# A change to a kernel

A Trainium2 kernel in raw Bass. Each change is traced through the code before it is run; then its result is given, and at the end why.

## The inputs

From the reference program:

~~~python
kernel_name = 'mk_xattn_ffn_d2_seqx_r4_d4caa7'
~~~

The reference program's inputs, by name, type and shape:

~~~text
x: float32 [32, 112, 256]
ctx_1024: float32 [32, 375, 256]
L0_xattn_Wk: float32 [256, 256]
L0_xattn_Wv: float32 [256, 256]
L0_xattn_bv: float32 [256]
L0_xattn_Wq: float32 [256, 256]
L0_xattn_bq: float32 [256]
L0_xattn_Wo: float32 [256, 256]
L0_xattn_bo: float32 [256]
L0_ffn_gate_kernel: float32 [256, 16]
L0_ffn_gate_bias: float32 [16]
L0_ffn_w_gate: float32 [16, 256, 128]
L0_ffn_w_up: float32 [16, 256, 128]
L0_ffn_w_down: float32 [16, 128, 256]
L0_ffn_sw_gate: float32 [256, 256]
L0_ffn_sw_up: float32 [256, 256]
L0_ffn_sw_down: float32 [256, 256]
L1_xattn_Wq: float32 [256, 256]
L1_xattn_bq: float32 [256]
L1_xattn_Wk: float32 [256, 256]
L1_xattn_bk: float32 [256]
L1_xattn_Wv: float32 [256, 256]
L1_xattn_bv: float32 [256]
L1_xattn_Wo: float32 [256, 256]
L1_xattn_bo: float32 [256]
L1_ffn_ew: float32 [6, 3]
L1_ffn_act_w: float32 [6]
L1_ffn_We: float32 [20, 256, 256]
L1_ffn_be: float32 [20, 256]
L1_ffn_Wq: float32 [6, 256, 256]
L1_ffn_Wk: float32 [6, 256, 256]
L1_ffn_Wv: float32 [6, 256, 256]
L1_ffn_Wo: float32 [6, 256, 256]
L1_ffn_ln_g: float32 [256]
L1_ffn_ln_b: float32 [256]
~~~

## The kernel

This version passes the check below. Parts that the changes do not touch are left out, as marked.

~~~python
from contextlib import ExitStack
import concourse.bass as bass
import numpy as np
from concourse import mybir
ALU = mybir.AluOpType
ACT = mybir.ActivationFunctionType
AX = mybir.AxisListType.X
F32 = mybir.dt.float32
I32 = mybir.dt.int32
P = 128
B, S, D = 32, 112, 256
SC = 375
NT, CT = 3, 125
NB = 4
T = NB * S
G = B // NB
DC = D // P
E, M = 16, 128
NG, GE = 4, 4
XH, XD = 16, 16
NODES, PREV = 6, 5
FH, FD = 8, 32
STRIPS = 4
L0_EPS, DAG_EPS = 1e-5, 1e-6
MASKED = -1e30
DAG = []
_at = 0
for _c in range(NODES):
# ... lines 29 to 36 stand in the diff
    with ExitStack() as ctx:
        def sb(name, shape, dt=F32):
            return ctx.enter_context(nc.sbuf_tensor(name, shape, dt))
        def sem(name):
# ... lines 41 to 52 stand in the diff
        f_kk = sb("f_kk", [P, NODES, DC, D])
        f_vv = sb("f_vv", [P, NODES, DC, D])
        f_wo = sb("f_wo", [P, NODES, DC, D])
        ident = sb("ident", [P, P])
        causal = sb("causal", [S, S])
        earlier = sb("earlier", [S, E * E])
        later_n = sb("later_n", [S, E])
        gbias = sb("gbias", [S, E])
        bias0 = sb("bias0", [S, D])
        bo1 = sb("bo1", [S, D])
        ln_g = sb("ln_g", [S, D])
        ln_b = sb("ln_b", [S, D])
        half_mask = sb("half_mask", [P, 2])
# ... lines 66 to 78 stand in the diff
            n = int(np.prod(shape))
            v = arena[:, at[0]:at[0] + n]
            at[0] += n
            assert at[0] <= ARENA, at[0]
            names = "abcd"[:len(shape)]
# ... lines 84 to 93 stand in the diff
        shared_at = at[0]
        pr0 = cut(NB, SC)
        qT, oT = cut(DC, T), cut(DC, T)
        pT0 = cut(2, NT * S)
        at[0] = shared_at
        sig, choice = cut(NB, E), cut(NB, E)
        pmax, padd = cut(NB * NG, 2), cut(NB * NG, 2)
        gscore = cut(NB * NG)
        gless, glink = cut(NB, NG * NG), cut(NB, NG * NG)
        grank, gback = cut(NB, NG), cut(NB, NG)
        rank, back = cut(NB, E), cut(NB, E)
        comb, csum = cut(NB, E), cut(NB)
        less = cut(NB, E * E)
        combT = cut(T)
        th, inter = cut(2, T), cut(2, T)
# ... lines 109 to 125 stand in the diff
        RING = 8
        nmax, nbias = sb("nmax", [S, RING, NB]), sb("nbias", [S, RING, NB])
        rsum, rinv = sb("rsum", [S, RING, NB]), sb("rinv", [S, RING, NB])
        setup_loaded = sem("setup_loaded")
        fused = sem("fused")
        fused_copied = sem("fused_copied")
        loaded = sem("loaded")
        inputs_used = sem("inputs_used")
# ... lines 134 to 137 left out
        q_ps, q_ready = sem("q_ps"), sem("q_ready")
        s_ps, max_ready = sem("s_ps"), sem("max_ready")
        masked = sem("masked")
        exp_done = sem("exp_done")
        t_ps, t_copied = sem("t_ps"), sem("t_copied")
        o_ps, o_ready = sem("o_ps"), sem("o_ready")
# ... lines 144 to 150 left out
        k_ps, k_ready = sem("k_ps"), sem("k_ready")
        v_ps, v_ready, v_zero = sem("v_ps"), sem("v_ready"), sem("v_zero")
        e_ps, e_ready = sem("e_ps"), sem("e_ready")
        rinv_ready, normed = sem("rinv_ready"), sem("normed")
        node_ready = sem("node_ready")
        fin_ps = sem("fin_ps")
        result = sem("result")
        stored = sem("stored")
        go_pe, go_act, go_dve, go_pool = sem("go_pe"), sem("go_act"), sem("go_dve"), sem("go_pool")
        per_iteration = [
            setup_loaded, fused, fused_copied, loaded, inputs_used, vec, norm_ready, turned, xnT_ready,
            q_ps, q_ready, s_ps, max_ready, masked, exp_done, t_ps, t_copied, o_ps, o_ready, out_ps,
            bias_added, logit_ps, sig_ready, comb_ready, combT_ps, combT_ready, gu_ps, th_ready, h1_done,
            h2_done, cb_ps, inter_ready, down_ps, k_ps, k_ready, v_ps, v_ready, v_zero, e_ps, e_ready,
            rinv_ready, normed, node_ready, fin_ps, result, stored,
# ... lines 166 to 183 stand in the diff
                n[0] += 16
                sp.dma_start(dst, src).then_inc(setup_loaded, 16)
            load(wq0[:], rows(a["L0_xattn_Wq"]))
            load(wk0[:], rows(a["L0_xattn_Wk"]))
            load(wv0[:], rows(a["L0_xattn_Wv"]))
            load(wo0[:], rows(a["L0_xattn_WoT"]))
            for i in range(NODES):
                load(weT[:, i], rows(a["L1_ffn_WeT"][DAG[i][1][1]]))
                load(weT[:, NODES + i], rows(a["L1_ffn_WeT"][DAG[i][2][1]]))
                load(f_edge[:, i], rows(a["L1_ffn_We"][DAG[i][0][1]]))
                load(wkv[:, i], rows(a["L1_ffn_Wk"][i]))
                load(wkv[:, NODES + i], rows(a["L1_ffn_Wv"][i]))
                load(f_wq[:, i], rows(a["L1_ffn_Wq"][i]))
                load(f_wo[:, i], rows(a["L1_ffn_Wo"][i]))
            load(x_wq[:], rows(a["L1_xattn_WqT"]))
            load(x_wk[:], rows(a["L1_xattn_WkT"]))
            load(x_wv[:], rows(a["L1_xattn_WvT"]))
            load(x_wo[:], rows(a["L1_xattn_WoT"]))
            load(gatek[:], rows(a["L0_ffn_gate_kernel"]))
# ... lines 203 to 229 left out
            sp.wait_ge(setup_loaded, n[0])
            counts["setup"] = n[0]
            def load_group(g):
                sp.dma_start(xg[0:S], a["x"][bass.ds(g * T, T), :].rearrange("(b s) d -> s b d", s=S)).then_inc(loaded, 16)
                for b in range(NB):
                    sp.dma_start(ctxg[0:CT, b], a["ctx"][bass.ds((g * NB + b) * SC, SC), :].rearrange(
                        "(t p) d -> p t d", p=CT)).then_inc(loaded, 16)
                sp.dma_start(ctxT[:], a["ctxT"][:, bass.ds(g * NB * SC, NB * SC)].rearrange(
                    "(c p) s -> p c s", p=P)).then_inc(loaded, 16)
            def store_group(g, dst, src):
                sp.wait_ge(result, 2)
                sp.dma_start(dst[bass.ds(g * T, T), :].rearrange("(b s) d -> s b d", s=S), src[0:S]).then_inc(stored, 16)
                sp.wait_ge(stored, 16)
            LOADS = 16 * (2 + NB)
            sp.wait_ge(result, 1)
            load_group(0)
            sp.wait_ge(loaded, LOADS)
            release()
            with sp.Fori(0, G - 1) as g:
                sp.wait_ge(inputs_used, 1)
                load_group(g + 1)
                store_group(g, x2_dram, xn)
                sp.wait_ge(loaded, LOADS)
                release()
            store_group(G - 1, x2_dram, xn)
            def load_group2(g):
                sp.dma_start(yg[0:S], x2_dram[bass.ds(g * T, T), :].rearrange("(b s) d -> s b d", s=S)).then_inc(loaded, 16)
                for c in range(DC):
# ... lines 258 to 270 stand in the diff
        def _(pe):
            mm = nc.tensor.matmul
            pe.wait_ge(setup_loaded, counts["setup"])
            jobs = [(wq0, wk0), (wv0, wo0)] + [(weT[:, i], wkv[:, i]) for i in range(2 * NODES)]
            for i, (lhsT, rhs) in enumerate(jobs):
                if i >= 8:
                    pe.wait_ge(fused_copied, i - 7)
                for o in range(DC):
                    for c in range(DC):
                        last = mm(bank[i % 8][:, o * D:(o + 1) * D], lhsT[:, c, o * P:(o + 1) * P], rhs[:, c, :],
# ... lines 281 to 284 left out
            for o in range(DC):
                for c in range(DC):
                    mm(bank[i % 8][:, o:o + 1], wk0[:, c, o * P:(o + 1) * P], raw_bq0[:, c:c + 1],
                       start=(c == 0), stop=(c == DC - 1))
            for k in range(2 * NODES):
# ... lines 290 to 300 left out
            def go():
                pe.wait_ge(go_pe, 1)
                pe.sem_clear(go_pe)
            def turn(k):
                for b in range(NB):
                    pe.wait_ge(norm_ready, NB * k + b + 1)
                    for c in range(DC):
                        src = (xn if phase == 1 else yn)[0:S, b, c * P:(c + 1) * P]
                        last = nc.tensor.transpose(bank[c][:, b * S:(b + 1) * S], src, ident[0:S, 0:S])
                last.then_inc(turned, 1)
            def project(bank0, w, xT, done):
                for o in range(DC):
                    for c in range(DC):
                        last = mm(bank[bank0 + o][:, 0:T], w[:, c, o * P:(o + 1) * P], xT[:, c, :],
                                  start=(c == 0), stop=(c == DC - 1))
                    last.then_inc(done, 1)
            def project_tokens(bank0, xT, w, done):
                for b in range(NB):
                    for c in range(DC):
                        last = mm(bank[bank0 + b // 2][0:S, (b % 2) * D:(b % 2 + 1) * D],
                                  xT[:, c, b * S:(b + 1) * S], w[:, c, :], start=(c == 0), stop=(c == DC - 1))
                    if b % 2:
                        last.then_inc(done, 1)
            phase = 1
            with pe.Fori(0, G):
# ... lines 326 to 329 left out
                pe.wait_ge(q_ready, DC)
                for b in range(NB):
# ... lines 332 to 334 left out
                    last.then_inc(s_ps, 1)
                for i in range(NB + 1):
                    if i < NB:
                        pe.wait_ge(exp_done, i + 1)
                        if i >= 2:
                            pe.wait_ge(t_copied, i - 1)
# ... lines 341 to 343 left out
                        last.then_inc(t_ps, 1)
                    if i >= 1:
                        b = i - 1
                        pe.wait_ge(t_copied, b + 1)
# ... lines 348 to 351 left out
                        last.then_inc(o_ps, 1)
# ... lines 353 to 361 left out
                for k in range(E + 3):
                    if k < E + 2:
# ... lines 364 to 367 left out
                        for w, bk in ((w_gate, 4), (w_up, 6)):
                            for c in range(DC):
                                last = mm(bank[bk + k % 2][:, 0:T], w[:, k, c, :], xnT[:, c, :],
                                          start=(c == 0), stop=(c == DC - 1))
                        last.then_inc(gu_ps, 1)
                    if k == 1:
                        pe.wait_ge(comb_ready, 1)
                        for b in range(NB):
                            last = nc.tensor.transpose(bank[3][0:E, b * S:(b + 1) * S], comb[0:S, b, :], ident[0:S, 0:S])
                        last.then_inc(combT_ps, 1)
                    if 2 <= k < E + 2:
# ... lines 379 to 381 left out
                        mm(bank[2 + k % 2][:, 0:T], ident[0:E, k - 2:k - 1].to_broadcast([E, P]), combT[0:E, :],
                           start=True, stop=True).then_inc(cb_ps, 1)
                    if k >= 1:
                        pe.wait_ge(inter_ready, k)
                        for b in range(NB):
                            last = mm(bank[b // 2][0:S, (b % 2) * D:(b % 2 + 1) * D],
# ... lines 388 to 455 stand in the diff
                for b in range(NB):
                    for c in range(DC):
                        last = nc.tensor.transpose(bank[2 + b // 2][0:S, (b % 2) * D + c * P:(b % 2) * D + (c + 1) * P],
                                                   node[NODES][:, c, b * S:(b + 1) * S], ident[:, :])
                    if b % 2:
                        last.then_inc(fin_ps, 1)
        @block.scalar
        def _(act):
            def go():
                act.wait_ge(go_act, 1)
                act.sem_clear(go_act)
            def take_turned(k, dst):
                act.wait_ge(turned, k + 1)
                for c in range(DC):
                    nc.scalar.activation(dst[:, c, :], bank[c][:, 0:T], ACT.Identity).then_inc(xnT_ready, 1)
            with act.Fori(0, G):
                go()
                take_turned(0, xnT)
                for o in range(DC):
                    act.wait_ge(q_ps, o + 1)
                    nc.scalar.activation(qT[:, o, :], bank[2 + o][:, 0:T], ACT.Identity,
                                         bias=bq0[:, o:o + 1]).then_inc(q_ready, 1)
                for b in range(NB):
                    act.wait_ge(max_ready, b + 1)
                    nc.scalar.activation(pr0[0:S, b, :], bank[4 + b][0:S, 0:SC], ACT.Exp, bias=nbias[:, 0, b:b + 1],
                                         scale=float(D) ** -0.5, accum_out=rsum[:, 0, b:b + 1]).then_inc(exp_done, 1)
                act.wait_ge(o_ps, NB)
                for c in range(DC):
                    nc.scalar.activation(oT[:, c, :], bank[2 + c][:, 0:T], ACT.Identity).then_inc(o_ready, 1)
                take_turned(1, xnT)
                act.wait_ge(logit_ps, 1)
                nc.scalar.activation(sig[0:S], bank[2][0:S, 0:NB * E].rearrange("p (b e) -> p b e", b=NB),
                                     ACT.Tanh, scale=0.5).then_inc(sig_ready, 1)
                for k in range(E + 2):
                    act.wait_ge(gu_ps, k + 1)
                    if k >= 2:
# ... lines 492 to 541 stand in the diff
            chain = [0]
            def link(ins):
                chain[0] += 1
                ins.then_inc(vec, 1)
                dve.wait_ge(vec, chain[0])
            def go():
                dve.wait_ge(go_dve, 1)
                dve.sem_clear(go_dve)
                chain[0] = 0
            def layernorm(dst, src, eps, k):
                if k:
                    dve.wait_ge(norm_ready, NB * k)
                for b in range(NB):
                    last = V.bn_stats(stats[:, b, :], src[0:S, b, :])
                link(last)
                for b in range(NB):
                    last = V.bn_aggr(mv[:, b, :], stats[:, b, :])
                link(last)
                link(V.tensor_scalar(rs_v[:], mv[:, :, 1], eps, None, ALU.add))
                link(V.tensor_single_scalar(rs_y[:].bitcast(I32), rs_v[:].bitcast(I32), 1, ALU.arith_shift_right))
                link(V.tensor_scalar(rs_y[:].bitcast(I32), rs_y[:].bitcast(I32), -1.0, float(0x5F3759DF), ALU.mult, ALU.add))
                for _ in range(4):
                    link(V.tensor_tensor(rs_t[:], rs_v[:], rs_y[:], ALU.mult))
                    link(V.scalar_tensor_tensor(rs_t[:], rs_t[:], -0.5, rs_y[:], ALU.mult, ALU.mult))
                    link(V.scalar_tensor_tensor(rs_y[:], rs_t[:], 1.5, rs_y[:], ALU.add, ALU.mult))
                for b in range(NB):
                    V.tensor_scalar(dst[0:S, b, :], src[0:S, b, :], mv[:, b, 0:1], rs_y[:, b:b + 1],
# ... lines 569 to 575 stand in the diff
                dve.wait_ge(fused, i + 1)
                V.tensor_copy(dst, bank[i % 8][:, :].rearrange("p (c n) -> p c n", c=DC)).then_inc(fused_copied, 1)
            i = len(dsts)
            dve.wait_ge(fused, i + 1)
            V.tensor_copy(bq0[:], bank[i % 8][:, 0:DC])
            for k in range(2):
                last = V.tensor_tensor(be_kv[:, k], bank[i % 8][:, 2 + k * NODES * DC:2 + (k + 1) * NODES * DC].rearrange(
                    "p (n c) -> p n c", c=DC), ewc[:, :, 1 + k:2 + k].to_broadcast([P, NODES, DC]), ALU.mult)
            last.then_inc(fused_copied, 1)
            dve.wait_ge(fused, i + 2)
            V.tensor_tensor(bias0[:], bank[(i + 1) % 8][0:S, 0:D], bias0[:], ALU.add).then_inc(result, 1)
            def route():
                s64 = choice[0:S]
                link(V.tensor_scalar(s64, sig[0:S], 0.5, 0.5, ALU.mult, ALU.add))
                link(V.tensor_tensor(s64, s64, gbias[:].unsqueeze(1).to_broadcast([S, NB, E]), ALU.add))
                quads = s64.rearrange("p b (g h w) -> p (b g) h w", g=NG, h=2)
                V.tensor_tensor(pmax[0:S], quads[:, :, :, 0], quads[:, :, :, 1], ALU.max)
                link(V.tensor_tensor(padd[0:S], quads[:, :, :, 0], quads[:, :, :, 1], ALU.add))
                link(V.tensor_tensor(gscore[0:S], pmax[0:S, :, 0], pmax[0:S, :, 1], ALU.add))
# ... lines 595 to 621 left out
                V.scalar_tensor_tensor(comb[0:S], comb[0:S], 2.5, csum[0:S].unsqueeze(2).to_broadcast([S, NB, E]),
                                       ALU.mult, ALU.mult).then_inc(comb_ready, 1)
            with dve.Fori(0, G):
                go()
                layernorm(xn, xg, L0_EPS, 0)
                for b in range(NB):
                    dve.wait_ge(s_ps, b + 1)
                    link(V.tensor_reduce(nmax[:, 0, b:b + 1], bank[4 + b][0:S, 0:SC], axis=AX, op=ALU.max))
                    V.tensor_scalar(nbias[:, 0, b:b + 1], nmax[:, 0, b:b + 1], -float(D) ** -0.5, None,
                                    ALU.mult).then_inc(max_ready, 1)
                for b in range(NB):
                    dve.wait_ge(t_ps, b + 1)
                    if b >= 2:
                        dve.wait_ge(o_ps, b - 1)
                    V.tensor_copy(pT0[0:CT, b % 2, :], bank[b % 2][0:CT, 0:NT * S]).then_inc(t_copied, 1)
                dve.wait_ge(exp_done, NB)
# ... lines 638 to 643 left out
                last.then_inc(inputs_used, 1)
                dve.wait_ge(inputs_used, 1)
# ... lines 646 to 648 left out
                for k in range(E + 2):
# ... lines 650 to 652 left out
                    V.scalar_tensor_tensor(h1[:, k % 2, :], th[:, k % 2, :], 1.0, bank[4 + k % 2][:, 0:T],
                                           ALU.add, ALU.mult).then_inc(h1_done, 1)
# ... lines 655 to 657 left out
                    if k < 2:
                        V.scalar_tensor_tensor(inter[:, k % 2, :], h1[:, k % 2, :], 0.5, bank[6 + k % 2][:, 0:T],
                                               ALU.mult, ALU.mult).then_inc(inter_ready, 1)
                    else:
                        V.scalar_tensor_tensor(h2[:, k % 2, :], h1[:, k % 2, :], 0.5, bank[6 + k % 2][:, 0:T],
                                               ALU.mult, ALU.mult).then_inc(h2_done, 1)
                        dve.wait_ge(h2_done, k - 1)
                        dve.wait_ge(cb_ps, k - 1)
                        V.tensor_tensor(inter[:, k % 2, :], h2[:, k % 2, :], bank[2 + k % 2][:, 0:T], ALU.mult).then_inc(inter_ready, 1)
                    if k == 0:
                        dve.wait_ge(combT_ps, 1)
                        V.tensor_copy(combT[0:E, :], bank[3][0:E, 0:T]).then_inc(combT_ready, 1)
                dve.wait_ge(down_ps, E + 2)
# ... lines 671 to 711 stand in the diff
                    dve.wait_ge(v_ps, h + 1)
                    for par in range(2):
# ... lines 714 to 747 stand in the diff
                V.tensor_tensor(x3[0:S], yn[0:S], x3[0:S], ALU.add).then_inc(result, 2)
        @block.gpsimd
        def _(pool):
            def go():
                pool.wait_ge(go_pool, 1)
                pool.sem_clear(go_pool)
            def rows_add(dst, src, bias, done):
                nc.gpsimd.tensor_tensor(dst[0:S], src[0:S], bias[:].unsqueeze(1).to_broadcast([S, NB, D]),
                                        ALU.add).then_inc(done, 1)
# ... lines 757 to 762 stand in the diff
                rows_add(x3, yg, bo1, bias_added)
                for n, *_ in X + [s for f in F for s in f]:
                    if n == len(X):
                        pool.wait_ge(norm_ready, 2 * NB)
                        rows_add(x3, x3, ln_b, bias_added)
                    pool.wait_ge(rinv_ready, n + 1)
# ... lines 769 to 777 stand in the diff
    f = {k: np.asarray(v) for k, v in inputs.items()}
    def t(w):
        return np.swapaxes(w, -1, -2)
    def col(b):
        return t(b.reshape(*b.shape[:-1], DC, P))
    x = f["x"].reshape(B * S, D)
    ctx = f["ctx_1024"].reshape(B * SC, D)
# ... lines 785 to 790 left out
    for name in ("L0_xattn_Wo", "L1_xattn_Wq", "L1_xattn_Wk", "L1_xattn_Wv", "L1_xattn_Wo", "L1_ffn_We"):
        arrays[name + "T"] = t(f[name])
    for name in ("L0_xattn_bq", "L0_xattn_bv", "L1_xattn_bq", "L1_xattn_bk", "L1_xattn_bv"):
        arrays[name] = col(f[name])
    arrays["L1_ffn_beT"] = col(f["L1_ffn_be"])
    i = np.arange(E)
# ... lines 797 to 809 left out
~~~

## The check

Each version is built for the chip and then run in the instruction-level simulator with its race detector on. The run must end, and the outputs must be finite and agree with the reference within bounds. A version can fail by a data race, a semaphore race, a deadlock, NaN or inf, wrong values, a read of memory that it has not written, or a refusal by the build. The simulator fills memory that was never written with NaN and refuses most reads of bytes that still belong to an earlier tile.

## Change 1, to the kernel above

~~~diff
--- before.py
+++ after.py
@@ -29,8 +29,8 @@
     _n = min(_c + 1, PREV)
     DAG.append(((_c - 1, _at + _n - 1), (_c - _n, _at), (_c - _n + _n // 2, _at + _n // 2)))
     _at += _n
-X_SETS = [(c, par, j) for c in range(DC) for par in range(2) for j in range(STRIPS)]
-F_SETS = [(c, 0, j) for c in range(DC) for j in range(STRIPS)]
+X_SETS = [(c, b, par) for c in range(DC) for b in range(NB) for par in range(2)]
+F_SETS = [(c, b, 0) for c in range(DC) for b in range(NB)]
 def rows(ap):
     return ap.rearrange("(c p) n -> p c n", p=P)
 def build(nc, a, out):
@@ -41,12 +41,6 @@
             return ctx.enter_context(nc.semaphore(name))
         bank = [ctx.enter_context(nc.psum_tensor(f"bank{i}", [P, 512], F32)) for i in range(8)]
         x2_dram = nc.dram_tensor("x2_scratch", [B * S, D], F32, kind="Internal").ap()
-        score0 = sb("score0", [P, DC, D])
-        value0 = sb("value0", [P, DC, D])
-        gatek = sb("gatek", [P, DC, E])
-        w_gate = sb("w_gate", [P, E + 2, DC, M])
-        w_up = sb("w_up", [P, E + 2, DC, M])
-        w_down = sb("w_down", [P, E + 2, D])
         x_wq, x_wk, x_wv, x_wo = (sb(f"x_w{n}", [P, DC, D]) for n in "qkvo")
         f_edge = sb("f_edge", [P, NODES, DC, D])
         f_wq = sb("f_wq", [P, NODES, DC, D])
@@ -66,13 +60,13 @@
         bq0 = sb("bq0", [P, DC])
         raw_bq0, raw_bv0 = sb("raw_bq0", [P, DC]), sb("raw_bv0", [P, DC])
         bq1, bk1, bv1 = sb("bq1", [P, DC]), sb("bk1", [P, DC]), sb("bv1", [P, DC])
-        bk1_half = sb("bk1_half", [P, 2, DC])
+        bq1_half = sb("bq1_half", [P, 2, DC])
         ewc = sb("ewc", [P, NODES, 3])
         actw = sb("actw", [P, NODES])
         be_in = sb("be_in", [P, 3, NODES, DC])
         be_q = sb("be_q", [P, NODES, DC])
         be_kv = sb("be_kv", [P, 2, NODES, DC])
-        ARENA = 19000
+        ARENA = 33800
         arena = sb("arena", [P, ARENA])
         at = [0]
         def cut(*shape):
@@ -84,10 +78,17 @@
             if len(shape) == 1:
                 return v
             return v.rearrange(f"p ({' '.join(names)}) -> p {' '.join(names)}", **dict(zip(names, shape)))
+        score0 = cut(DC, D)
+        value0 = cut(DC, D)
+        gatek = cut(DC, E)
+        w_gate = cut(E + 2, DC, M)
+        w_up = cut(E + 2, DC, M)
+        w_down = cut(E + 2, D)
+        tiles_at = at[0]
         wk0, wq0, wv0, wo0 = cut(DC, D), cut(DC, D), cut(DC, D), cut(DC, D)
         weT = cut(2 * NODES, DC, D)
         wkv = cut(2 * NODES, DC, D)
-        at[0] = 0
+        at[0] = tiles_at
         xg, xn, x1, xb = cut(NB, D), cut(NB, D), cut(NB, D), cut(NB, D)
         xnT = cut(DC, T)
         ctxg, ctxT = cut(NB, NT, D), cut(DC, NB * SC)
@@ -109,17 +110,18 @@
         h1, h2 = cut(2, T), cut(2, T)
         at[0] = 0
         yg, x3 = cut(NB, D), cut(NB, D)
+        cT = cut(DC, T)
         slots_at = at[0]
         node = [cut(DC, T) for _ in range(NODES + 1)]
-        kT = cut(2, DC, T)
-        qhT, aT = cut(DC, T), cut(DC, T)
+        keys = [cut(DC, NB, STRIPS, S) for _ in range(2)]
+        qhT = cut(2, DC, T)
+        aT = cut(DC, T)
         vv = cut(2, NB, D)
-        pr, pn, sm = cut(2, NB * S), cut(2, NB * S), cut(2, NB * S)
-        SLOTS = 5
-        pT = cut(SLOTS, NB * S)
-        cT, ynT = node[1], node[2]
-        at[0] = slots_at + 4 * DC * T
-        yn = cut(NB, D)
+        pr, pn, sm = cut(2, STRIPS * S), cut(2, STRIPS * S), cut(2, STRIPS * S)
+        SLOTS = 3
+        pT = cut(SLOTS, STRIPS * S)
+        ynT = cut(DC, T)
+        yn, yr = cut(NB, D), cut(NB, D)
         stats = sb("stats", [S, NB, 6])
         mv = sb("mv", [S, NB, 2])
         rs_v, rs_y, rs_t = sb("rs_v", [S, NB]), sb("rs_y", [S, NB]), sb("rs_t", [S, NB])
@@ -166,18 +168,14 @@
         ]
         counts = {}
         block = ctx.enter_context(nc.Block())
-        def heads(sets, base, mask):
-            return [(base + i, *s) for i, s in enumerate(sets)]
-        X = heads(X_SETS, 0, True)
-        F = [heads(F_SETS, len(X_SETS) + c * len(F_SETS), False) for c in range(NODES)]
-        NX = len(X_SETS) // STRIPS
-        NF = len(F_SETS) // STRIPS
+        X = [(i, *s) for i, s in enumerate(X_SETS)]
+        F = [[(len(X) + c * len(F_SETS) + i, *s) for i, s in enumerate(F_SETS)] for c in range(NODES)]
         @block.sync
         def _(sp):
-            def release():
+            def release(*engines):
                 for s in per_iteration:
                     sp.sem_clear(s)
-                for s in (go_pe, go_act, go_dve, go_pool):
+                for s in engines or (go_pe, go_act, go_dve, go_pool):
                     sp.sem_inc(s, 1)
             n = [0]
             def load(dst, src):
@@ -258,13 +256,17 @@
                     sp.dma_start(cT[:, c].rearrange("p (b s) -> p b s", b=NB),
                                  a["ctxT"][c * P:(c + 1) * P, bass.ds(g * NB * SC, NB * SC)].rearrange(
                                      "p (b s) -> p b s", b=NB)[:, :, 0:S]).then_inc(loaded, 16)
+            release(go_pool)
+            sp.wait_ge(result, 1)
+            LOADS2 = 16 * (1 + DC)
             load_group2(0)
-            sp.wait_ge(loaded, 48)
+            sp.wait_ge(loaded, LOADS2)
             release()
             with sp.Fori(0, G - 1) as g:
+                sp.wait_ge(inputs_used, 1)
+                load_group2(g + 1)
                 store_group(g, out, x3)
-                load_group2(g + 1)
-                sp.wait_ge(loaded, 48)
+                sp.wait_ge(loaded, LOADS2)
                 release()
             store_group(G - 1, out, x3)
         @block.tensor
@@ -388,68 +390,89 @@
                                       inter[:, (k - 1) % 2, b * S:(b + 1) * S], w_down[:, k - 1, :],
                                       start=(k == 1 and b % 2 == 0), stop=(k == E + 2), skip_group_check=True)
                         last.then_inc(down_ps, 1)
-            def attend(sets, cross):
-                first = sets[0][0]
-                for i in range(len(sets) + 4):
-                    if i < len(sets):
-                        n, c, par, j = sets[i]
-                        if i >= 4:
-                            pe.wait_ge(masked if cross else exp_done, n - 3)
-                        rows_ = slice(32 * j, 32 * j + 32)
-                        for b in range(NB):
-                            last = mm(bank[j][0:S, b * S:(b + 1) * S], qhT[rows_, c, b * S:(b + 1) * S],
-                                      kT[rows_, par, c, b * S:(b + 1) * S], start=True, stop=True)
-                        last.then_inc(s_ps, 1)
-                    if 0 <= i - 3 < len(sets):
-                        n = first + i - 3
-                        pe.wait_ge(normed, n + 1)
-                        if n >= 2:
-                            pe.wait_ge(t_copied, n - 1)
-                        for b in range(NB):
-                            last = nc.tensor.transpose(bank[4 + n % 2][0:S, b * S:(b + 1) * S],
-                                                       pn[0:S, n % 2, b * S:(b + 1) * S], ident[0:S, 0:S])
-                        last.then_inc(t_ps, 1)
-                    if i >= 7 and (i - 4) % STRIPS == STRIPS - 1:
-                        n, c, par, _ = sets[i - 4]
-                        pe.wait_ge(t_copied, n + 1)
-                        for b in range(NB):
-                            for j in range(STRIPS):
-                                at_ = n - (STRIPS - 1) + j
-                                col = c * P + 32 * j
-                                last = mm(bank[6 + c][32 * j:32 * j + 32, b * S:(b + 1) * S],
-                                          vv[0:S, par, b, col:col + 32], pT[0:S, at_ % SLOTS, b * S:(b + 1) * S],
-                                          start=(not cross or (par == 0 and b == 0)), stop=(not cross or par == 1),
-                                          skip_group_check=True)
-                        last.then_inc(o_ps, 1)
+            def attend(sets, cross, values, after_first, draining):
+                first, c_n = sets[0][0], len(sets)
+                def scores(n, c, b, par):
+                    if n - 3 >= first:
+                        pe.wait_ge(masked if cross else exp_done, n - 2)
+                    mm(bank[n % 3][0:S, 0:T], qhT[:, par, c, b * S:(b + 1) * S],
+                       keys[after_first][:, c, b].rearrange("p j s -> p (j s)"),
+                       start=True, stop=True).then_inc(s_ps, 1)
+                def turn_probs(n):
+                    pe.wait_ge(normed, n + 1)
+                    if n:
+                        pe.wait_ge(t_copied, n)
+                    for j in range(STRIPS):
+                        last = nc.tensor.transpose(bank[3][0:S, j * S:(j + 1) * S],
+                                                   pn[0:S, n % 2, j * S:(j + 1) * S], ident[0:S, 0:S])
+                    last.then_inc(t_ps, 1)
+                def weigh(n, c, b, par):
+                    pe.wait_ge(t_copied, n + 1)
+                    for j in range(STRIPS):
+                        col = c * P + 32 * j
+                        last = mm(bank[6 + c][32 * j:32 * j + 32, b * S:(b + 1) * S],
+                                  vv[0:S, par if cross else after_first, b, col:col + 32],
+                                  pT[0:S, n % SLOTS, j * S:(j + 1) * S],
+                                  start=(par == 0), stop=(par == 1 or not cross))
+                    last.then_inc(o_ps, 1)
+                for i in range(3):
+                    scores(*sets[i])
+                values()
+                for i in range(3, c_n + 4):
+                    if i - 3 < c_n:
+                        turn_probs(first + i - 3)
+                    if i < c_n:
+                        scores(*sets[i])
+                    elif i - c_n < len(draining):
+                        draining[i - c_n]()
+                    if i >= 4:
+                        weigh(*sets[i - 4])
+            def wait_all(waits):
+                for s, n in waits:
+                    pe.wait_ge(s, n)
             phase = 2
             with pe.Fori(0, G):
                 go()
-                project(2, x_wk, cT, k_ps)
-                project_tokens(4, cT, x_wv, v_ps)
+                project(4, x_wk, cT, k_ps)
+                project_tokens(2, cT, x_wv, v_ps)
                 turn(0)
                 pe.wait_ge(xnT_ready, DC)
-                project(6, x_wq, ynT, q_ps)
-                pe.wait_ge(q_ready, DC)
-                pe.wait_ge(k_ready, 2 * DC)
+                pe.wait_ge(k_ready, DC * STRIPS)
+                project(4, x_wq, ynT, q_ps)
+                pe.wait_ge(q_ready, 2 * DC)
                 pe.wait_ge(v_ready, 4)
-                attend(X, True)
+                attend(X, True, lambda: None, 1, [])
                 pe.wait_ge(o_ready, DC)
                 project_tokens(0, aT, x_wo, out_ps)
                 turn(1)
                 pe.wait_ge(xnT_ready, 2 * DC)
                 for c in range(NODES):
                     (nq, _), (nk, _), (nv, _) = DAG[c]
+                    def keys_chunk(c, o):
+                        src = node[DAG[c][1][0] + 1]
+                        for i in range(DC):
+                            last = mm(bank[4 + o][:, 0:T], f_kk[:, c, i, o * P:(o + 1) * P], src[:, i, :],
+                                      start=(i == 0), stop=(i == DC - 1))
+                        last.then_inc(k_ps, 1)
+                    def values():
+                        pe.wait_ge(k_ready, DC * STRIPS * (c + 2))
+                        project_tokens(4, node[nv + 1], f_vv[:, c], v_ps)
+                        pe.wait_ge(v_ready, 4 + 2 * (c + 1))
+                    def next_keys(o):
+                        def step():
+                            keys_chunk(c + 1, o)
+                        return step
                     if c:
                         pe.wait_ge(node_ready, DC * c)
-                    project(6, f_edge[:, c], node[nq + 1], e_ps)
-                    project(2, f_kk[:, c], node[nk + 1], k_ps)
-                    project_tokens(4, node[nv + 1], f_vv[:, c], v_ps)
+                    project(2, f_edge[:, c], node[nq + 1], e_ps)
+                    if c == 0:
+                        for o in range(DC):
+                            keys_chunk(0, o)
                     pe.wait_ge(e_ready, DC * (c + 1))
                     project(0, f_wq[:, c], node[c + 1], q_ps)
-                    pe.wait_ge(q_ready, DC * (c + 2))
-                    pe.wait_ge(k_ready, 2 * DC + DC * (c + 1))
-                    pe.wait_ge(v_ready, 4 + 2 * (c + 1))
-                    attend(F[c], False)
+                    pe.wait_ge(q_ready, 2 * DC + DC * (c + 1))
+                    pe.wait_ge(k_ready, DC * STRIPS * (c + 2))
+                    attend(F[c], False, values, c % 2, [next_keys(0), next_keys(1)] if c < NODES - 1 else [])
                     pe.wait_ge(o_ready, DC * (c + 2))
                     project(0, f_wo[:, c], aT, out_ps)
                 pe.wait_ge(node_ready, DC * NODES)
@@ -492,50 +515,58 @@
                         act.wait_ge(h1_done, k - 1)
                     nc.scalar.activation(th[:, k % 2, :], bank[4 + k % 2][:, 0:T], ACT.Tanh,
                                          scale=0.5).then_inc(th_ready, 1)
-            def attend(sets, cross, biases, rounds0, chunks0):
-                per_chunk = 2 if cross else 1
+            def key_strips(c, biases, scale):
+                for o in range(DC):
+                    act.wait_ge(k_ps, DC * (c + 1) + o + 1)
+                    for j in range(2):
+                        p = slice(32 * j, 32 * j + 32)
+                        nc.scalar.activation(keys[c % 2][p, o, :, j, :],
+                                             bank[4 + o][p, 0:T].rearrange("p (b s) -> p b s", b=NB), ACT.Identity,
+                                             bias=biases[p, o:o + 1], scale=scale[p] if scale is not None else 1.0
+                                             ).then_inc(k_ready, 1)
+            def attend(sets, cross, biases, after_exps):
+                per_chunk = len(sets) // DC
                 def evacuate(c):
-                    act.wait_ge(o_ps, rounds0 + per_chunk * (c + 1))
+                    act.wait_ge(o_ps, sets[(c + 1) * per_chunk - 1][0] + 1)
                     nc.scalar.activation(aT[:, c, :], bank[6 + c][:, 0:T], ACT.Identity,
                                          bias=biases[:, c:c + 1]).then_inc(o_ready, 1)
                 scale = float(XD if cross else FD) ** -0.5
-                for i, (n, _, _, j) in enumerate(sets):
+                for i, (n, _, _, _) in enumerate(sets):
                     act.wait_ge(max_ready, n + 1)
                     if n >= 2:
                         act.wait_ge(normed, n - 1)
-                    for b in range(NB):
-                        src = sm[0:S, n % 2, b * S:(b + 1) * S] if cross else bank[j][0:S, b * S:(b + 1) * S]
-                        last = nc.scalar.activation(pr[0:S, n % 2, b * S:(b + 1) * S], src, ACT.Exp,
-                                                    bias=nbias[:, n % RING, b:b + 1], scale=scale,
-                                                    accum_out=rsum[:, n % RING, b:b + 1])
+                    for j in range(STRIPS):
+                        src = sm[0:S, n % 2, j * S:(j + 1) * S] if cross else bank[n % 3][0:S, j * S:(j + 1) * S]
+                        last = nc.scalar.activation(pr[0:S, n % 2, j * S:(j + 1) * S], src, ACT.Exp,
+                                                    bias=nbias[:, n % RING, j:j + 1], scale=scale,
+                                                    accum_out=rsum[:, n % RING, j:j + 1])
                     last.then_inc(exp_done, 1)
-                    if i == STRIPS * per_chunk + 3:
+                    if i == per_chunk + 3 and i < len(sets) - 1:
                         evacuate(0)
+                after_exps()
+                if per_chunk + 3 >= len(sets) - 1:
+                    evacuate(0)
                 evacuate(1)
             with act.Fori(0, G):
                 go()
-                for o in range(DC):
-                    act.wait_ge(k_ps, o + 1)
-                    for par in range(2):
-                        nc.scalar.activation(kT[:, par, o, :], bank[2 + o][:, 0:T], ACT.Identity,
-                                             scale=half_mask[:, par:par + 1],
-                                             bias=bk1_half[:, par, o:o + 1]).then_inc(k_ready, 1)
+                key_strips(-1, bk1, None)
                 take_turned(0, ynT)
                 for o in range(DC):
                     act.wait_ge(q_ps, o + 1)
-                    nc.scalar.activation(qhT[:, o, :], bank[6 + o][:, 0:T], ACT.Identity,
-                                         bias=bq1[:, o:o + 1]).then_inc(q_ready, 1)
-                attend(X, True, bv1, 0, 0)
+                    for par in range(2):
+                        nc.scalar.activation(qhT[:, par, o, :], bank[4 + o][:, 0:T], ACT.Identity,
+                                             scale=half_mask[:, par:par + 1],
+                                             bias=bq1_half[:, par, o:o + 1]).then_inc(q_ready, 1)
+                attend(X, True, bv1, lambda: None)
                 take_turned(1, node[0])
+                def node_keys(c):
+                    key_strips(c, be_kv[:, 0, c], ewc[:, c, 1:2])
+                node_keys(0)
                 for c in range(NODES):
                     for o in range(DC):
-                        act.wait_ge(k_ps, DC * (c + 1) + o + 1)
-                        nc.scalar.activation(kT[:, 0, o, :], bank[2 + o][:, 0:T], ACT.Identity,
-                                             scale=ewc[:, c, 1:2], bias=be_kv[:, 0, c, o:o + 1]).then_inc(k_ready, 1)
-                    for o in range(DC):
                         act.wait_ge(q_ps, DC * (c + 1) + o + 1)
-                        nc.scalar.activation(qhT[:, o, :], bank[o][:, 0:T], ACT.Identity).then_inc(q_ready, 1)
-                    attend(F[c], False, be_kv[:, 1, c], NX + NF * c, 0)
+                        nc.scalar.activation(qhT[:, 0, o, :], bank[o][:, 0:T], ACT.Identity).then_inc(q_ready, 1)
+                    attend(F[c], False, be_kv[:, 1, c], (lambda: node_keys(c + 1)) if c < NODES - 1 else (lambda: None))
         @block.vector
         def _(dve):
             V = nc.vector
@@ -569,7 +600,7 @@
                                     ALU.subtract, ALU.mult).then_inc(norm_ready, 1)
             dve.wait_ge(setup_loaded, counts["setup"])
             for par in range(2):
-                V.tensor_scalar(bk1_half[:, par, :], bk1[:], half_mask[:, par:par + 1], None, ALU.mult)
+                V.tensor_scalar(bq1_half[:, par, :], bq1[:], half_mask[:, par:par + 1], None, ALU.mult)
             V.tensor_tensor(be_q[:], be_in[:, 0], ewc[:, :, 0:1].to_broadcast([P, NODES, DC]), ALU.mult)
             dsts = [score0[:], value0[:]] + [f_kk[:, i] for i in range(NODES)] + [f_vv[:, i] for i in range(NODES)]
             for i, dst in enumerate(dsts):
@@ -671,41 +702,55 @@
                 for h in range(2):
                     V.tensor_tensor(xn[0:S, 2 * h:2 * h + 2, :], bank[h][0:S, :].rearrange("p (b d) -> p b d", b=2),
                                     x1[0:S, 2 * h:2 * h + 2, :], ALU.add).then_inc(result, 1)
-            def attend(sets, cross):
+            def key_strips(c, o, biases, scale):
+                dve.wait_ge(k_ps, DC * (c + 1) + o + 1)
+                for j in range(2, STRIPS):
+                    p = slice(32 * j, 32 * j + 32)
+                    V.tensor_scalar(keys[c % 2][p, o, :, j, :],
+                                    bank[4 + o][p, 0:T].rearrange("p (b s) -> p b s", b=NB),
+                                    scale[p] if scale is not None else 1.0, biases[p, o:o + 1],
+                                    ALU.mult, ALU.add).then_inc(k_ready, 1)
+            def attend(sets, cross, values, draining):
                 scale = float(XD if cross else FD) ** -0.5
-                first = sets[0][0]
-                for i in range(len(sets) + 3):
-                    if i < len(sets):
-                        n, _, _, j = sets[i]
+                first, c_n = sets[0][0], len(sets)
+                for i in range(c_n + 3):
+                    if i >= 3:
+                        n = first + i - 3
+                        dve.wait_ge(t_ps, n + 1)
+                        if n >= SLOTS:
+                            dve.wait_ge(o_ps, n - SLOTS + 1)
+                        V.tensor_copy(pT[0:S, n % SLOTS, :], bank[3][0:S, 0:T]).then_inc(t_copied, 1)
+                    if i < c_n:
+                        n = sets[i][0]
                         dve.wait_ge(s_ps, n + 1)
                         if n >= RING:
                             dve.wait_ge(max_ready, n - RING + 1)
-                        src = bank[j][0:S, 0:T].rearrange("p (b s) -> p b s", b=NB)
+                        src = bank[n % 3][0:S, 0:T].rearrange("p (j s) -> p j s", j=STRIPS)
                         if cross:
                             if n >= 2:
                                 dve.wait_ge(exp_done, n - 1)
-                            smv = sm[0:S, n % 2, :].rearrange("p (b s) -> p b s", b=NB)
-                            V.tensor_tensor(smv, src, causal[:].unsqueeze(1).to_broadcast([S, NB, S]),
+                            smv = sm[0:S, n % 2, :].rearrange("p (j s) -> p j s", j=STRIPS)
+                            V.tensor_tensor(smv, src, causal[:].unsqueeze(1).to_broadcast([S, STRIPS, S]),
                                             ALU.add).then_inc(masked, 1)
                             dve.wait_ge(masked, n + 1)
                             src = smv
                         link(V.tensor_reduce(nmax[:, n % RING, :], src, axis=AX, op=ALU.max))
                         V.tensor_scalar(nbias[:, n % RING, :], nmax[:, n % RING, :], -scale, None,
                                         ALU.mult).then_inc(max_ready, 1)
-                    if 0 <= i - 1 < len(sets):
+                    elif i - c_n < len(draining):
+                        draining[i - c_n]()
+                    if 0 <= i - 1 < c_n:
                         n = first + i - 1
                         dve.wait_ge(exp_done, n + 1)
                         if n >= RING:
                             dve.wait_ge(normed, n - RING + 1)
                         V.reciprocal(rinv[:, n % RING, :], rsum[:, n % RING, :]).then_inc(rinv_ready, 1)
-                    if 0 <= i - 3 < len(sets):
-                        n = first + i - 3
-                        dve.wait_ge(t_ps, n + 1)
-                        if n >= SLOTS:
-                            dve.wait_ge(o_ps, (n - SLOTS) // STRIPS + 1)
-                        V.tensor_copy(pT[0:S, n % SLOTS, :], bank[4 + n % 2][0:S, 0:T]).then_inc(t_copied, 1)
+                    if i == 2 and values is not None:
+                        values()
             with dve.Fori(0, G):
                 go()
+                for o in range(DC):
+                    key_strips(-1, o, bk1, None)
                 layernorm(yn, yg, L0_EPS, 0)
                 dve.wait_ge(v_zero, 1)
                 for h in range(2):
@@ -714,34 +759,42 @@
                         halves = "p (s w d) -> p s w d"
                         V.tensor_copy(
                             vv[0:S, par, 2 * h:2 * h + 2, :].rearrange("p b n -> p (b n)").rearrange(halves, w=2, d=XD)[:, :, par, :],
-                            bank[4 + h][0:S, :].rearrange(halves, w=2, d=XD)[:, :, par, :]).then_inc(v_ready, 1)
-                attend(X, True)
+                            bank[2 + h][0:S, :].rearrange(halves, w=2, d=XD)[:, :, par, :]).then_inc(v_ready, 1)
+                attend(X, True, None, [])
                 dve.wait_ge(bias_added, 1)
                 for h in range(2):
                     dve.wait_ge(out_ps, h + 1)
                     last = V.tensor_tensor(x3[0:S, 2 * h:2 * h + 2, :], bank[h][0:S, :].rearrange("p (b d) -> p b d", b=2),
                                            x3[0:S, 2 * h:2 * h + 2, :], ALU.add)
-                link(last)
+                last.then_inc(inputs_used, 1)
+                dve.wait_ge(inputs_used, 1)
                 layernorm(yn, x3, L0_EPS, 1)
+                def node_keys(c, o):
+                    return lambda: key_strips(c, o, be_kv[:, 0, c], ewc[:, c, 1:2])
                 for c in range(NODES):
                     for o in range(DC):
                         dve.wait_ge(e_ps, DC * c + o + 1)
-                        V.tensor_scalar(node[c + 1][:, o, :], bank[6 + o][:, 0:T], ewc[:, c, 0:1], be_q[:, c, o:o + 1],
+                        V.tensor_scalar(node[c + 1][:, o, :], bank[2 + o][:, 0:T], ewc[:, c, 0:1], be_q[:, c, o:o + 1],
                                         ALU.mult, ALU.add).then_inc(e_ready, 1)
-                    for h in range(2):
-                        dve.wait_ge(v_ps, 2 * (c + 1) + h + 1)
-                        V.tensor_scalar(vv[0:S, 0, 2 * h:2 * h + 2, :], bank[4 + h][0:S, :].rearrange("p (b d) -> p b d", b=2),
-                                        ewc[0:S, c, 2:3], None, ALU.mult).then_inc(v_ready, 1)
-                    attend(F[c], False)
+                    if c == 0:
+                        node_keys(0, 0)()
+                        node_keys(0, 1)()
+                    def values(c=c):
+                        for h in range(2):
+                            dve.wait_ge(v_ps, 2 * (c + 1) + h + 1)
+                            V.tensor_scalar(vv[0:S, c % 2, 2 * h:2 * h + 2, :],
+                                            bank[4 + h][0:S, :].rearrange("p (b d) -> p b d", b=2),
+                                            ewc[0:S, c, 2:3], None, ALU.mult).then_inc(v_ready, 1)
+                    attend(F[c], False, values, [node_keys(c + 1, 0), node_keys(c + 1, 1)] if c < NODES - 1 else [])
                     for o in range(DC):
                         dve.wait_ge(out_ps, 2 + DC * c + o + 1)
                         V.scalar_tensor_tensor(node[c + 1][:, o, :], bank[o][:, 0:T], actw[:, c:c + 1], node[c + 1][:, o, :],
                                                ALU.mult, ALU.add).then_inc(node_ready, 1)
                 for h in range(2):
                     dve.wait_ge(fin_ps, h + 1)
-                    last = V.tensor_copy(yg[0:S, 2 * h:2 * h + 2, :], bank[2 + h][0:S, :].rearrange("p (b d) -> p b d", b=2))
+                    last = V.tensor_copy(yr[0:S, 2 * h:2 * h + 2, :], bank[2 + h][0:S, :].rearrange("p (b d) -> p b d", b=2))
                 link(last)
-                layernorm(yn, yg, DAG_EPS, 2)
+                layernorm(yn, yr, DAG_EPS, 2)
                 dve.wait_ge(norm_ready, 3 * NB)
                 dve.wait_ge(bias_added, 2)
                 link(V.tensor_tensor(yn[0:S], yn[0:S], ln_g[:].unsqueeze(1).to_broadcast([S, NB, D]), ALU.mult))
@@ -757,6 +810,10 @@
             with pool.Fori(0, G):
                 go()
                 rows_add(xb, xg, bias0, bias_added)
+            go()
+            for k in keys:
+                last = nc.gpsimd.memset(k[:], 0.0)
+            last.then_inc(result, 1)
             with pool.Fori(0, G):
                 go()
                 nc.gpsimd.memset(vv[0:S], 0.0).then_inc(v_zero, 1)
@@ -769,9 +826,9 @@
                     if n >= 2:
                         pool.wait_ge(t_ps, n - 1)
                     nc.gpsimd.tensor_tensor(
-                        pn[0:S, n % 2, :].rearrange("p (b s) -> p b s", b=NB),
-                        pr[0:S, n % 2, :].rearrange("p (b s) -> p b s", b=NB),
-                        rinv[:, n % RING, :].unsqueeze(2).to_broadcast([S, NB, S]), ALU.mult).then_inc(normed, 1)
+                        pn[0:S, n % 2, :].rearrange("p (j s) -> p j s", j=STRIPS),
+                        pr[0:S, n % 2, :].rearrange("p (j s) -> p j s", j=STRIPS),
+                        rinv[:, n % RING, :].unsqueeze(2).to_broadcast([S, STRIPS, S]), ALU.mult).then_inc(normed, 1)
 def kernel(**inputs):
     from concourse import bacc
     from concourse.bass_utils import run_bass_kernel_spmd
~~~

### Trace

1. Hunks in order.
 - X_SETS and F_SETS become (c, b, par): 16 and 8 entries.
 - score0, value0, gatek, w_gate, w_up and w_down move into the arena. bk1_half becomes bq1_half, and ARENA goes from 19000 to 33800.
 - Phase 2 gets new cuts: cT, two keys buffers, qhT with par, SLOTS=3, ynT, yn, yr.
 - `release(*engines)` can release a subset. SP gains a pool-only release, LOADS2, and prefetch under inputs_used.
 - PE attend: score banks n%3, transposes in bank 3, values in 4/5, outputs in 6+c, with next keys made while draining.
 - ACT and DVE split the key strips; DVE uses yr.
 - Pool zeroes keys and multiplies by strip.

2. Space. The removed buffers are 512+512+32+3·4608 = 14880 floats, and the arena grows by 14800, so the total shrinks.
 - Setup: 14880+2048+12288 = 29216.
 - Phase 1: 14880 plus xg..ctxT 11064 gives 25944. The first branch adds 3964 and the second 5620, giving 31564.
 - Phase 2: 2048+896+6272+7168+1792+896+2048+2688+1344+896+2048 = 28096.
 - All are below 33800. The moved weights lie below tiles_at, so phase 1 tiles do not overwrite them.

3. Does zeroing keys (9216..16384) hit live data such as w_down or xn? `release(go_pool)` follows `store_group(G - 1, x2_dram, xn)`, which waits result 2 and stored 16. Result follows the last down_ps and the DVE adds, so the phase 1 readers are done. Pool takes go, memsets both buffers and increments result on the last one. SP waits result 1 before load_group2(0) and the full release, so every engine's first keys access is ordered. PE, ACT and DVE stay parked at their own go meanwhile.
 The memset pattern has four free dimensions, all contiguous; the Trainium skill describes a 4-D operand layout with the channel count separate, so it fits.

4. Prefetch. `sp.wait_ge(inputs_used, 1)` precedes writing yg and cT. The yg readers are the DVE layernorm and Pool's `rows_add(x3, yg, bo1, bias_added)`; DVE waits bias_added 1 before the x3 adds whose last one increments inputs_used. The cT readers are two PE projections, done before out_ps. Late uses of yg are gone (yr), and cT no longer aliases node[1]. LOADS2 = 48 matches three DMAs, and loaded was cleared by the prior release. This closes.

5. Key counts. ACT writes j=0,1 and DVE j=2,3, for each o: 4+4 = 8 = DC*STRIPS. PE waits 8, then 8(c+2): 16 at node 0, 56 at node 5. Can another increment stand in? Chunks for c+1 are issued only in draining, after that wait, so the value cannot exceed it early.
 k_ps: cross gives 2 and node c waits 2(c+1)+o+1, matching one increment per chunk.

6. ACT and DVE read bank 4+o at the same time. Is that a PSUM conflict? ACT takes partitions 0-63, DVE 64-127. The Trainium skill's PSUM page says engines in different quadrants of one bank run clean. PE rewrites 4/5 only after k_ready, q_ready or v_ready: x_wq after k_ready 8; node 0 keys after q_ready 4; values after k_ready 8(c+2); next keys after v_ready 4+2(c+1). It closes on the quadrant split.

7. Meaning of the scores. keys[p,o,b,j,s] is nonzero only for p in strip j, and later writes touch only `keys[c % 2][p, o, :, j, :]`, so zeros persist. One matmul with qhT[:, par, c, b] gives four heads in 448 columns. Cross halves are masked in q by half_mask, with bias bq1_half = bq1·half_mask, which is consistent. q_ready is 4 for cross (2*DC), then +2 per node.

8. The attend pipeline, X (first=0).
 - PE does scores 0,1,2 into banks 0,1,2. Step 3: turn_probs(0) needs normed 1; scores(3) into bank 0 needs masked 1. Step 4: weigh(0) needs t_copied 1.
 - DVE step i copies n=i-3, then takes the max of i, then the reciprocal of i-1. Normed of i-3 needs DVE step i-2, already past. t_copied for turn n needs step i-1. pT slot n%3 needs o_ps n-2, the weigh at PE step i-2. No cycle.
 - Last: step 19 weighs set 15 after t_copied 16.
 - ACT evacuate(0) at i=11 waits o_ps 8, from PE step 11, whose waits are met by DVE step 10. No dependency returns to ACT's exp 12.

9. Ring slots. sm waits exp_done n-1; pr waits normed n-1; pn waits t_ps n-1. nbias slot n%8 is reused after the reciprocal of n-8 saw its exp. rsum reuse follows normed n-1. All close.

10. Accumulation in bank 6+c. For each quadrant j the order is (b,par0) start, then (b,par1) add, then b+1. Does the start at b+1 clear a live group? The Trainium skill says it clears bits of the bank on that quadrant, not data, and b's pair is finished by then. The four strips open together lie in different quadrants. All 128 partitions and 448 columns are written before evacuation. skip_group_check is gone here; no open group is restarted in one quadrant.

11. Nodes, c=0: first=16. Edges go to banks 2/3 and keys 0 to 4/5; e_ready 2, then f_wq into 0/1, q_ready 6, k_ready 16. Scores use banks 1,2,0, all evacuated. values() on PE follows three scores; DVE calls values at i==2, after reciprocals that need only exps 16 and 17. No deadlock. vv[c%2] was last read by an earlier weigh.
 - Draining: PE step 8 does turn 5, then key chunk 0; DVE step 8 copies 5, evacuates strips, then takes the reciprocal of the last set. PE step 10's turn 7 needs that reciprocal, earlier in DVE order. ACT, after exp 7, does the strips and then waits o_ps.
 - Node 1 keys come from node[0]; node 5's from node[1]; never the node being finished. keys[(c+1)%2] had its last read in F[c-1].
 - c=5 has an empty draining list on all three engines.

12. Tail: fin goes into banks 2/3 after node_ready 12, yr is written before layernorm, and result +2. Pool's `n == len(X)` is 16, the first node set. out_ps 2+2c+o+1 matches.

13. Lines left out (the setup loads, the start of phase 1's PE loop) are not judged. Nothing printed fails. The riskiest new access is the joint ACT/DVE read of bank 4+o, closed by `for j in range(2, STRIPS)` against `for j in range(2)`. A pass is forecast, with some doubt over the group check and the larger memset pattern.

Verdict before the run: it passes the check (chance of passing: 80 in 100).

### Result

The version passed the check.

## Why change 1 passed

A near version failed with a semaphore race:

~~~text
SemaphoreRace: SP (I-426) increments semaphore 146:go_pe from 0 to 1 but is not ordered after PE (I-985), which cleared it: on hardware the increment may land before that and be discarded.
~~~

From that version to this one:

~~~diff
--- before.py
+++ after.py
@@ -173,8 +173,8 @@
         @block.sync
         def _(sp):
-            def release():
+            def release(*engines):
                 for s in per_iteration:
                     sp.sem_clear(s)
-                for s in (go_pe, go_act, go_dve, go_pool):
+                for s in engines or (go_pe, go_act, go_dve, go_pool):
                     sp.sem_inc(s, 1)
             n = [0]
@@ -257,5 +257,5 @@
                                  a["ctxT"][c * P:(c + 1) * P, bass.ds(g * NB * SC, NB * SC)].rearrange(
                                      "p (b s) -> p b s", b=NB)[:, :, 0:S]).then_inc(loaded, 16)
-            release()
+            release(go_pool)
             sp.wait_ge(result, 1)
             LOADS2 = 16 * (1 + DC)
@@ -431,5 +431,4 @@
                 for s, n in waits:
                     pe.wait_ge(s, n)
-            go()
             phase = 2
             with pe.Fori(0, G):
@@ -549,5 +548,4 @@
                     evacuate(0)
                 evacuate(1)
-            go()
             with act.Fori(0, G):
                 go()
@@ -750,5 +748,4 @@
                     if i == 2 and values is not None:
                         values()
-            go()
             with dve.Fori(0, G):
                 go()
~~~

The delicate place is the extra handshake that lets Pool zero `keys` before phase 2. A `go` semaphore is raised by SP in `release` and cleared by the engine in `go()`. The message states the rule: SP may raise it again only once that clear is ordered before the increment, or the increment may land first and be discarded.

In the near version a plain `release()` raised all four, and PE, ACT and DVE each ran an extra `go()` before their loops. SP then waited only `sp.wait_ge(result, 1)`, which Pool's last memset supplies. Nothing connected PE's clear to that wait, so the next `release()`, after `LOADS2`, could raise `go_pe` too early. The message names `go_pe`; ACT and DVE had the same shape, but the message does not name them.

This version calls `release(go_pool)` and drops the three extra `go()` calls. Pool waits and clears `go_pool`, runs the memsets, and only then gives `result`, so SP's wait covers the one clear that happened. PE, ACT and DVE take their next `go` from the full `release()`. Later releases follow `store_group`, whose `sp.wait_ge(result, 2)` depends on each engine's work after its `go()`. The pass is the simulator's; a chip run was not run.

The trace in hindsight. The forecast was right. Step 3 decided it: Pool takes its go and increments `result` on the last memset, SP waits that, and PE, ACT and DVE "stay parked at their own go meanwhile". That is the structure the near version broke. The step argued only from access to `keys` and did not test the clear of a `go` semaphore against its next increment, which is the near version's fault. Step 13 instead named the ACT and DVE reads of one bank as the riskiest access.

The doubts about the group check and the memset pattern are settled for the build and simulator. Lines left out were not used.

To carry over. When an extra round of a raise-and-clear handshake is added, check for each engine released that the controller's next wait depends on that engine's clear; release only the engines whose completion is awaited.
